# A change to a kernel

A Trainium2 kernel in raw Bass. Each change is traced through the code before it is run; then its result is given, and at the end why.

## The inputs

From the reference program:

~~~python
kernel_name = 'mk_seq_preln_d1_jaxref_r4_b1bb38'
~~~

The reference program's inputs, by name, type and shape:

~~~text
L0_attn_q_x: float32 [4, 2048, 256]
L0_attn_ln1_w: float32 [256]
L0_attn_ln1_b: float32 [256]
L0_attn_wq: float32 [256, 256]
L0_attn_bq: float32 [256]
L0_attn_wk: float32 [256, 256]
L0_attn_bk: float32 [256]
L0_attn_wv: float32 [256, 256]
L0_attn_bv: float32 [256]
L0_attn_wo: float32 [256, 256]
L0_attn_bo: float32 [256]
L0_attn_ln2_w: float32 [256]
L0_attn_ln2_b: float32 [256]
L0_attn_fc_w: float32 [256, 1024]
L0_attn_fc_b: float32 [1024]
L0_attn_proj_w: float32 [1024, 256]
L0_attn_proj_b: float32 [256]
L0_ffn_gate_w: float32 [8, 256]
L0_ffn_gate_b: float32 [8]
L0_ffn_expert_w: float32 [8, 256, 256]
L0_ffn_expert_b: float32 [8, 256]
~~~

## The kernel

This version passes the check below. Parts that the changes do not touch are left out, as marked.

~~~python
import numpy as np
from contextlib import ExitStack
import concourse.bass as bass
from concourse import mybir
BATCH, SEQ, D = 4, 2048, 256
H, HD = 16, 16
MLP = 4 * D
E = 8
TOP = 2
P = 128
NC = D // P
NM = MLP // P
T = 512
SUB = T // P
TILES = BATCH * SEQ // T
PER_BATCH = SEQ // T
RING = 4
XRING = 4
X2RING = 1
SLOTS = 4
NQ = 4
QT = T // NQ
HALF = QT // 2
TB = 2
TA = 2 * TB
BLOCK = TA * H
KG = HALF // (2 * TA)
ROUNDS = 4
TERMS = ((0, 0), (1, 0), (0, 1))
EPS = 1e-5
DEN_EPS = 1e-6
LAG = {"L": 0, "DS": 0, "D1": 0, "X": 0, "DV": 0, "DQ": 0, "DK": 0, "K0": 1, "K1": 1, "VL": 1, "VT": 1, "B0": 1, "Y": 2, "N": 2, "A2": 2, "R": 2, "YB": 2, "SA": 2, "N0": 2,
       "H": 2, "J7": 3, "JA": 3, "XS": 4, "J2": 4, "Z": 4, "E": 4, "F1": 7, "F3": 7, "F4": 7, "FX": 7, "XL": 7, "F2": 7}
FULL = ["L", "XS", "VL", "K0", "M1", "J2", "Y", "M2", "K1", "DS", "M3", "Z", "D1", "N0", "M4", "XL", "X", "J7", "JA", "YB", "E", "VT", "N", "DV", "A2",
        "DQ", "R", "DK", "F1", "H", "F3", "F4", "SA", "B0", "FX", "F2"]
HEAD = ["L", "XS", "VL", "K0", "M1", "J2", "Y", "M2", "K1", "DS", "M3", "Z", "D1", "N0", "M4", "XL", "E", "X", "J7", "JA", "YB", "G", "VT", "N", "DV", "A2",
        "DQ", "R", "DK", "F1", "H", "F3", "F4", "SA", "B0", "FX", "F2"]
def of_round(r):
    return "BC" if r[0] == "M" else r[0], int(r[1]) - 1
def rounds(name):
    out = {}
    for r in range(ROUNDS):
        c, b = {
            "pw_full0": (1, 0), "pw_free0": (1, 0), "pw_full1": (1, 0), "pw_free1": (1, 0), "rest_ready": (2, 0),
            "sa_full0": (0, r % 2 == 0), "sa_free0": (0, r % 2 == 0), "sa_full1": (0, r % 2 == 0), "sa_free1": (0, r % 2 == 0),
            "sc_full": (0, r == 1), "sc_free": (0, r == 1),
            "nd_out": (0, 16 * (r % 2)), "num_in0": (0, 48 * (r == 1)), "num_in1": (0, 48 * (r == ROUNDS - 1)),
        }[name]
        out.update({f"B{r + 1}": int(b), f"C{r + 1}": int(c), f"M{r + 1}": int(b) + int(c)})
    return out
INC = {
    "sa_full0": {"X": 1, "DV": 1, "DK": 1, **rounds("sa_full0")}, "sa_free0": {"X": 1, "DV": 1, "DK": 1, **rounds("sa_free0")},
    "sa_full1": {"X": 1, "DV": 1, "DK": 1, **rounds("sa_full1")}, "sa_free1": {"X": 1, "DV": 1, "DK": 1, **rounds("sa_free1")},
    "sb_full0": {"E": 1, "A2": 1, "F1": 1}, "sb_free0": {"E": 1, "A2": 1, "F1": 1}, "sb_full1": {"E": 1, "A2": 1, "F1": 1}, "sb_free1": {"E": 1, "A2": 1, "F1": 1},
    "pw_full0": {"W1": 1, "WS": 1, "VT": 1, "DQ": 1, "H": 1, "G": 1, **rounds("pw_full0")},
    "pw_free0": {"W1": 1, "WS": 1, "VT": 1, "DQ": 1, "H": 1, "G": 1, **rounds("pw_free0")},
    "pw_full1": {"VT": 1, "DQ": 1, "H": 1, **rounds("pw_full1")},
    "pw_free1": {"VT": 1, "DQ": 1, "H": 1, **rounds("pw_free1")},
    "sc_full": {"B0": 1, **rounds("sc_full")}, "sc_free": {"B0": 1, **rounds("sc_free")},
    "pj_full0": {"J7": 1, "F3": 1, "F2": 1}, "pj_free0": {"JA": 1, "F3": 1, "F2": 1},
    "pj_full1": {"J7": 1, "F3": 1, "F2": 1}, "pj_free1": {"JA": 1, "F3": 1, "F2": 1},
    "x_in": {"L": 16},
    "x2_out": {"XS": 16}, "x2_in": {"XL": 16},
    "var_ready": {"DS": 1, "A2": 1}, "rstd_ready": {"DS": 1, "A2": 1},
# ... lines 65 to 79 left out
    "x_sum": {"P": 1, "FX": 2 * E},
    "choice_ready": {"G": 1}, "chosen_in": {"P": 16, "G": 64},
    "pool_chain": {"YB": 1},
}
PARTS = {"DQ": (0, NC), "DK": (NC, 2 * NC), "DV": (2 * NC, 3 * NC)}
class Place:
    def __init__(self, stage, i, base, rates):
        self.stage, self.i, self.base, self.rates = stage, i, base, rates
        self.t = i - LAG[stage] if stage in LAG else None
    def at(self, name, more=0):
        value = self.base.get(name, 0) + more
        for index, rate in self.rates:
            if rate.get(name, 0):
                value = index * rate[name] + value
        return value
def total(stages):
    out = {}
    for name, by in INC.items():
        out[name] = sum(by.get(s, 0) for s in stages)
    return out
def plus(a, b, times=1):
    return {k: a.get(k, 0) + times * b.get(k, 0) for k in INC}
def walk(eng, run):
    base = total(["P"])
    def stages(names, i, rates):
        nonlocal base
        for s in names:
            run(Place(s, i, base, rates))
            base = plus(base, total([s]))
    def loop(lo, hi, names):
        nonlocal base
        rate = total(names)
        at = base
        with eng.Fori(0, hi - lo) as k:
            stages(names, k + lo, [(k, rate)])
        base = plus(at, rate, hi - lo)
    first = ["L", "DS", "D1", "X", "DV", "DQ", "DK"]
    second = ["K0", "K1", "VL", "VT", "B0"]
    late = ["XS", "J2", "Z", "E"]
    last = ["XL", "F1", "F3", "F4", "FX", "F2"]
    def without(names, *out):
        return [s for s in names if s not in out]
    stages(["DS"], 0, [])
    stages(["L"], 1, [])
    stages(["D1", "W1", "X", "DV", "DQ", "DK"], 0, [])
    stages(["DS", "D1", "VL", "K0", "K1", "X", "DV", "DQ", "DK", "WS", "VT", "B0"], 1, [])
    stages([s.replace("M", "B") for s in without(FULL, "J7", "JA", *late, *last)], 2, [])
    stages(without(FULL, *late, *last), 3, [])
    loop(4, 7, without(FULL, *last))
    at, rate, head = base, total(FULL), total(HEAD)
    epoch = plus(head, rate, PER_BATCH - 1)
    with eng.Fori(0, 2) as e:
        stages(HEAD, e * PER_BATCH + 7, [(e, epoch)])
        with eng.Fori(0, PER_BATCH - 1) as k:
            stages(FULL, e * PER_BATCH + k + 8, [(e, epoch), (k, rate)])
    base = plus(at, epoch, 2)
    stages(HEAD, 15, [])
    stages(without(FULL, *first), 16, [])
    stages(without(FULL, *first, *second), 17, [])
    stages(["XS", "C1", "J2", "C2", "Z", "C3", "C4", "XL", "J7", "JA", "E", "F1", "F3", "F4", "FX", "F2"], 18, [])
    stages(["XS", "J2", "Z", "XL", "E", "G", "F1", "F3", "F4", "FX", "F2"], 19, [])
    loop(20, 23, last)
def build(nc, x, wqkv, wo, fcw, pjw, gw, ew, eb, cols, rows, ident_d, mask_d, out):
    f32 = mybir.dt.float32
    f32r = mybir.dt.float32r
    ALU = mybir.AluOpType
    ACT = mybir.ActivationFunctionType
    AX = mybir.AxisListType.X
    ctx = ExitStack()
    with ctx:
        def sb(name, shape, dt=f32):
            return ctx.enter_context(nc.sbuf_tensor(name, shape, dt))
        def sem(name):
            return ctx.enter_context(nc.semaphore(name))
# ... lines 154 to 160 left out
        NCOL = 4 * NC + 3 * NC + NM
# ... lines 162 to 197 left out
        fqk = sb("fqk", [P, 2 * NC, T])
        kq = sb("kq", [P, 2, 2, H * HALF])
        kd, qd = kq[:, 0], kq[:, 1]
        vb = sb("vb", [P, 2 * NQ * KG, 2 * HD])
        vd = sb("vd", [P, H * HALF])
        am = sb("am", [P, NQ, 512])
        expb, relub = am[:, 0:2], am[:, 2:4]
        nd = sb("nd", [P, NC + 2, T])
        ot = sb("ot", [P, H, QT])
        w_x = nd[:, NC + 1].rearrange("p (c d) -> p c d", c=NC)
        num, den = nd[:, 0:NC], nd[:, NC]
        x1 = sb("x1", [P, SUB, D])
        pb128 = sb("pb128", [P, NC, P])
# ... lines 211 to 219 left out
        choice_i = ctx.enter_context(nc.sbuf_tensor("choice_i", [P, 4], mybir.dt.int32))
        ps = ctx.enter_context(nc.psum_tensor("ps", [P, NQ, 512], f32))
        sa, sb2 = [ps[:, n] for n in range(2)], [ps[:, 2 + n] for n in range(2)]
        pw = [ctx.enter_context(nc.psum_tensor(f"pw{n}", [P, 512], f32))[:, :] for n in range(2)]
        pj = [ctx.enter_context(nc.psum_tensor(f"pj{n}", [P, 512], f32)) for n in range(2)]
        qk_dram = [nc.dram_tensor(f"scratch_{n}", (2, 4 * NQ, D, HALF // 2), f32, kind="Internal").ap() for n in "qk"]
        x2_dram = nc.dram_tensor("scratch_x2", (TILES, P, SUB, D), f32, kind="Internal").ap()
        v_dram = nc.dram_tensor("scratch_v", (D, T), f32, kind="Internal").ap()
        nd_dram = nc.dram_tensor("scratch_nd", (NQ, 2 * HD, H, QT), f32, kind="Internal").ap()
        S = {name: sem(name) for name in INC}
# ... lines 230 to 232 left out
        x0_in = sem("x0_in")
        split_done = sem("split_done")
        x_t = x.rearrange("(n s p) d -> n p s d", s=SUB, p=P)
        out_t = out.rearrange("(n s p) d -> n p s d", s=SUB, p=P)
        block = ctx.enter_context(nc.Block())
        held = sem("held")
        def waiter(eng, own=False):
            def wait(name, value):
                if not isinstance(value, int) or value > 0:
                    eng.wait_ge(S[name], value)
                    if own and not isinstance(value, int):
                        eng.sem_inc(held, 1)
            return wait
        def qk_bank(j):
            return (pw[j], f"pw_full{j}") if j < NC else (sa[j % NC], f"sa_full{j % NC}")
        def more_chosen(eng):
            return eng.value_load(choice_i[0:1, TOP:TOP + 1], min_val=0, max_val=1)
        @block.sync
        def _(sp):
            wait = waiter(sp, own=True)
            sp.dma_start(x_sb[:, 0], x_t[0]).then_inc(x0_in, 16)
            for n, (dst, src) in enumerate([
                (ident[:, :], ident_d), (col[:, :], cols), (w_qkv[:, :, :, :], wqkv), (row[:, :], rows),
                (mask[:, :], mask_d), (w_fc32, fcw), (w_o32, wo), (w_pj32, pjw),
                (w_g[:, :, :], gw),
            ]):
                sp.dma_start(dst, src).then_inc(w_in[n], 16)
            def run(p):
                at = p.at
# ... lines 262 to 269 left out
                if p.stage == "XL":
                    wait("x2_out", at("x2_out"))
                    wait("out_stored", at("out_stored"))
                    sp.dma_start(out_sb[:, :, :], x2_dram[p.t]).then_inc(S["x2_in"], 16)
                if p.stage in ("DQ", "DK"):
                    for n, c in ((0, "q"),) if p.stage == "DQ" else ((1, "k"),):
                        for m in range(NC):
                            wait("f_ready", at("f_ready", m + 1))
                            sp.dma_start(qk_dram[n][p.t % 2].rearrange("u (c p) t -> c p u t", p=P)[m],
                                         fqk[:, NC * n + m].rearrange("p (u t) -> p u t", t=HALF // 2)
                                         ).then_inc(S[f"{c}_out"], 16)
                if p.stage == "VL":
                    wait("v_out", at("v_out"))
                    for u in range(2):
                        wait(f"pw_full{u}", at(f"pw_full{u}"))
                    if isinstance(p.t, int) and p.t == 0:
                        sp.wait_ge(const_done, 4)
                    src = v_dram.rearrange("(h d) (j b v t) -> j b v d h t", d=HD, j=NQ, b=2, v=2)
                    for j in range(NQ):
                        for b in range(2):
                            for v in range(2):
                                sp.dma_start(vd[2 * j + b::2 * NQ].rearrange("p (v h t) -> p v h t", v=2, h=H)[:, v],
# ... lines 292 to 312 left out
                if p.stage == "FX":
                    wait("choice_ready", at("choice_ready"))
                    more = more_chosen(sp)
                    with sp.If(more > 0):
                        with sp.Fori(0, E) as e:
                            sp.wait_ge(S["x_sum"], at("x_sum", 2 * e))
                            sp.sem_inc(held, 1)
                            sp.dma_start(w_x, ew[:, e]).then_inc(S["xw_in"], 16)
                            sp.dma_start(b_e[:, TOP], eb[:, e]).then_inc(S["xw_in"], 16)
                    with sp.Else():
                        sp.sem_inc(S["xw_in"], 32 * E)
                if p.stage == "F2":
                    for u in range(2):
                        wait(f"pj_free{u}", at(f"pj_free{u}", 1))
                    sp.dma_start(out_t[p.t], out_sb[:, :, :]).then_inc(S["out_stored"], 16)
            walk(sp, run)
            sp.wait_ge(S["out_stored"], 16 * (TILES + 1))
        @block.gpsimd
        def _(pool):
            wait = waiter(pool)
            nc.gpsimd.memset(mhalf[:, :], -0.5).then_inc(const_done, 1)
            nc.gpsimd.memset(vd[:, :], 0.0).then_inc(const_done, 1)
            nc.gpsimd.memset(vb[:, :, :], 1.0).then_inc(const_done, 1)
            nc.gpsimd.memset(held_act[:, :], 0.0).then_inc(const_done, 1)
            nc.gpsimd.memset(zero[:, :], 0.0).then_inc(const_done, 1)
            for j in range(NQ):
                nc.gpsimd.memset(den_eps[32 * j:32 * (j + 1)], DEN_EPS).then_inc(const_done, 1)
                pool.wait_ge(const_done, 6 + 2 * j)
                nc.gpsimd.memset(den_eps[32 * j:32 * j + HD], 0.0).then_inc(const_done, 1)
            pool.wait_ge(const_done, 5 + 2 * NQ)
            pool.wait_ge(w_in[3], 16)
            pool.sem_inc(S["s_ready"], 1)
            pool.sem_inc(S["acc_ready"], 1)
            pool.sem_inc(S["out_stored"], 16)
            for name in ("x_mm", "x_ge", "x_sum"):
                pool.sem_inc(S[name], 1)
            pool.sem_inc(S["xw_in"], 16)
            pool.sem_inc(S["chosen_in"], 16)
            def rows_of(lo):
                return row[:, lo:lo + D].unsqueeze(1).broadcast_to([P, SUB, D])
            def run(p):
                at = p.at
                if p.stage == "DS":
                    wait("var_ready", at("var_ready", 1))
                    nc.gpsimd.tensor_tensor(rs1[:, p.t % RING], var2[:, :, :],
                                            mhalf[:, :].rearrange("p (a s) -> p a s", a=2), ALU.pow).then_inc(S["rstd_ready"], 1)
                if p.stage == "YB":
                    wait("y_ready", at("y_ready"))
                    for u in range(2):
                        wait(f"pj_free{u}", at(f"pj_free{u}"))
                    nc.gpsimd.tensor_tensor(x1[:, :, :], x1[:, :, :], rows_of(0), ALU.add).then_inc(S["yb_ready"], 1)
                    slot = x_sb[:, p.t % XRING]
                    nc.gpsimd.tensor_tensor(slot, slot, rows_of(D), ALU.add).then_inc(S["pool_chain"], 1)
                if p.stage == "A2":
                    wait("var_ready", at("var_ready", 1))
                    nc.gpsimd.tensor_tensor(rs[:, :], var2[:, 0], mhalf[:, 0:SUB], ALU.pow).then_inc(S["rstd_ready"], 1)
                if p.stage == "SA":
                    slot = x_sb[:, p.t % XRING]
                    wait("h_ready", at("h_ready"))
                    wait("acc_ready", at("acc_ready"))
                    wait("pool_chain", at("pool_chain"))
                    pool.sem_inc(held, 1)
                    nc.gpsimd.tensor_tensor(slot, slot, x1[:, :, :], ALU.add).then_inc(S["s_ready"], 1)
                if p.stage == "J2":
                    wait("varz_ready", at("varz_ready", 1))
                    nc.gpsimd.tensor_tensor(rsz[:, :], varz[:, :], mhalf[:, 0:SUB], ALU.pow).then_inc(S["rstdz_ready"], 1)
            walk(pool, run)
        @block.scalar
        def _(act):
            wait = waiter(act)
            act.wait_ge(fold_done, 1)
            act.wait_ge(const_done, 5 + 2 * NQ)
            def run(p):
                at = p.at
                if p.stage == "X":
                    wait("rest_ready", at("rest_ready"))
                    wait("acc_ready", at("acc_ready"))
                    for c in range(NC):
                        wait(f"sa_full{c}", at(f"sa_full{c}", 1))
# ... lines 392 to 446 left out
                if p.stage == "G":
# ... lines 448 to 453 left out
                    for n in range(TOP):
                        e = act.value_load(choice_i[0:1, n:n + 1], min_val=0, max_val=E - 1)
                        act.dma_start(w_e[:, n], ew[:, e]).then_inc(S["chosen_in"], 16)
                        act.dma_start(b_e[:, n], eb[:, e]).then_inc(S["chosen_in"], 16)
                if p.stage in ("F1", "F3"):
                    if p.stage == "F3":
                        nc.scalar.activation(held_act[:, 1:2], held_act[:, 0:1], ACT.Gelu)
                    e = 0 if p.stage == "F1" else 1
                    if e == 0:
                        wait("v_out", at("v_out"))
                    wait("chosen_in", at("chosen_in"))
                    wait("acc_ready", at("acc_ready", -NC * e))
                    for m in range(NC):
                        name, bank = (("sb", sb2[m]), ("pj", pj[m][:, :]))[e]
                        wait(f"{name}_full{m}", at(f"{name}_full{m}", 1))
                        nc.scalar.activation((ge, ge3)[e][:, m], bank, ACT.Gelu,
                                             bias=b_e[:, e, m:m + 1]).then_inc(S[f"{name}_free{m}"], 1)
                if p.stage == "FX":
                    more = more_chosen(act)
                    with act.If(more > 0):
                        wait("acc_ready", at("acc_ready"))
                        wait("v_out", at("v_out"))
                        with act.Fori(0, E) as e:
                            for m in range(NC):
                                act.wait_ge(S["x_mm"], at("x_mm", 2 * e + m + 1))
                                nc.scalar.activation(ge[:, m], pj[m][:, :], ACT.Gelu,
                                                     bias=b_e[:, TOP, m:m + 1]).then_inc(S["x_ge"], 1)
                    with act.Else():
                        act.sem_inc(S["x_ge"], 2 * E)
            walk(act, run)
        @block.vector
        def _(dve):
            wait = waiter(dve)
            def run(p):
                at = p.at
                links = [0]
                def link(ins):
                    links[0] += 1
                    ins.then_inc(S["dve_chain"], 1)
                    wait("dve_chain", at("dve_chain", links[0]))
                def transposed(*banks):
                    for name in banks:
                        wait(name, at(name))
                def hold():
                    nc.vector.memset(held_at[:, :], 0.0)
                def stats(src, into):
                    hold()
                    for s in range(SUB):
                        last = nc.vector.bn_stats(stat[:, s], src[:, s])
                    link(last)
                    hold()
                    for s in range(SUB):
                        last = nc.vector.bn_aggr(into[:, s], stat[:, s])
                    link(last)
                def normed(dst, src, mean, rstd):
                    for s in range(SUB):
                        last = nc.vector.tensor_scalar(dst[:, s], src[:, s], mean(s), rstd(s), ALU.subtract, ALU.mult)
                    return last
                if p.stage in ("DS", "D1", "Y"):
                    slot = p.t % XRING
                    m1 = mv1[:, p.t % RING]
                    r1 = rs1[:, p.t % RING]
                if p.stage == "DS":
                    if isinstance(p.t, int) and p.t == 0:
                        dve.wait_ge(x0_in, 16)
                    wait("x_in", at("x_in"))
                    stats(x_sb[:, slot], mv)
                    nc.vector.tensor_copy(m1, mv[:, :, :])
                    nc.vector.tensor_scalar(var2[:, 0], mv[:, :, 1], 1.0 + EPS, EPS * EPS, ALU.mult, ALU.add)
                    nc.vector.tensor_scalar(var2[:, 1], mv[:, :, 1], EPS, None, ALU.add).then_inc(S["var_ready"], 1)
                if p.stage == "D1":
                    wait("rstd_ready", at("rstd_ready"))
                    transposed("sa_full0", "sa_full1")
                    normed(xhat, x_sb[:, slot], lambda s: m1[:, s, 0:1], lambda s: r1[:, 0, s:s + 1]).then_inc(S["xhat_ready"], 1)
                if p.stage == "W1":
                    dve.wait_ge(w_in[1], 16)
                    dve.wait_ge(const_done, 4)
                    wait("pw_full0", at("pw_full0", 1))
                    nc.vector.tensor_tensor(b_qkv, b_qkv, pw[0][:, 0:3 * NC], ALU.add).then_inc(S["pw_free0"], 1)
# ... lines 533 to 538 left out
                    nc.vector.tensor_tensor(b_fc, b_fc, pw[0][:, 0:NM], ALU.add).then_inc(S["pw_free0"], 1)
# ... lines 540 to 551 left out
                if p.stage in ("DQ", "DK"):
                    c = p.stage[1].lower()
                    wait(f"{c}_out", at(f"{c}_out"))
                    for j in range(*PARTS[p.stage]):
# ... lines 556 to 558 left out
                        nc.vector.scalar_tensor_tensor(fqk[:, j], expb[:, j % 2], 1.0, relub[:, j % 2],
                                                       ALU.min, ALU.add).then_inc(S["f_ready"], 1)
                def masked():
                    wait("sc_full", at("sc_full", 1))
                    for j in range(NQ):
                        last = nc.vector.tensor_tensor(am[:, j].rearrange("p (k n) -> p k n", n=BLOCK),
                                                       ps[:, j].rearrange("p (k n) -> p k n", n=BLOCK),
                                                       mask[:, 0:BLOCK].unsqueeze(1).broadcast_to([P, KG, BLOCK]), ALU.mult)
                    last.then_inc(S["sc_free"], 1)
                if p.stage == "B0":
                    wait("f_ready", at("f_ready"))
                    masked()
                elif p.stage[0] in "BCM":
                    parts, r = of_round(p.stage)
                    for u in range(2):
                        if "C" in parts:
                            m = 2 * r + u
                            wait(f"pw_free{u}", at(f"pw_free{u}", 1))
                            nc.vector.tensor_tensor(hidden[:, m % SLOTS, 1], gelub[:, u], hidden[:, m % SLOTS, 0].bitcast(f32),
                                                    ALU.subtract).then_inc(S["rest_ready"], 1)
# ... lines 579 to 585 left out
                def divided(half):
                    def part(tile):
                        return tile.rearrange("p c (j b t) -> p c j b t", j=NQ, b=2)[:, :, :, half]
                    d = part(nd[:, NC:NC + 1])[:, 0]
                    wait(f"num_in{half}", at(f"num_in{half}"))
                    link(nc.vector.reciprocal(d, d))
                    for c in range(NC):
                        n = part(num)[:, c]
                        last = nc.vector.tensor_tensor(n, n, d, ALU.mult)
                    link(last)
# ... lines 596 to 618 left out
                if p.stage == "JA":
# ... lines 620 to 623 left out
                    for u in range(2):
                        wait(f"pj_full{u}", at(f"pj_full{u}"))
                        nc.vector.tensor_tensor(x2[:, 2 * u:2 * u + 2], pj[u][:, :].rearrange("p (s d) -> p s d", d=D),
                                                x_sb[:, p.t % XRING, 2 * u:2 * u + 2], ALU.add).then_inc(S[f"pj_free{u}"], 1)
                if p.stage == "J2":
                    x2 = x2_sb[:, p.t % X2RING]
                    for u in range(2):
                        wait(f"pj_free{u}", at(f"pj_free{u}"))
                    stats(x2, mvz)
                    nc.vector.tensor_scalar(varz[:, :], mvz[:, :, 1], EPS, None, ALU.add).then_inc(S["varz_ready"], 1)
                if p.stage == "Z":
                    x2 = x2_sb[:, p.t % X2RING]
                    wait("rstdz_ready", at("rstdz_ready"))
                    transposed("pw_full0", "pw_full1")
                    normed(z, x2, lambda s: mvz[:, s, 0:1], lambda s: rsz[:, s:s + 1]).then_inc(S["z_ready"], 1)
                if p.stage == "G":
                    for c in range(NC):
                        wait(f"sb_free{c}", at(f"sb_free{c}"))
                    link(nc.vector.reduce_sum(gs[:, 0:NC], pooled[:, :, :], AX))
                    for c in range(NC):
                        last = nc.vector.tensor_copy(pb128[:, c], gs[:, c:c + 1].broadcast_to([P, P]))
                    last.then_inc(S["pool_ready"], 1)
                    wait("pw_full0", at("pw_full0", 1))
                    link(nc.vector.scalar_tensor_tensor(g8[:, LOGIT], pw[0][:, 0:E], 1.0 / SEQ, row[:, 2 * D:2 * D + E],
                                                        ALU.mult, ALU.add))
                    nc.vector.memset(held_at[:, :], 0.0).then_inc(S["pw_free0"], 1)
                    link(nc.vector.max(g8[:, TOP8], g8[:, LOGIT]))
                    nc.vector.tensor_scalar(g8[:, SHIFTED], g8[:, LOGIT], g8[:, TOP8, 0:1], None,
# ... lines 652 to 670 left out
                        last = nc.vector.scalar_tensor_tensor(g8[:, ONE + n], g8[:, RANK], g8[:, RANK8, n:n + 1],
                                                              g8[:, GATE], ALU.is_equal, ALU.mult)
                    link(last)
                    nc.vector.reduce_sum(gtop[:, :], g8[:, ONE:ONE + TOP], AX).then_inc(S["gate_ready"], 1)
                if p.stage == "F1":
                    wait("gate_ready", at("gate_ready"))
                    for m in range(NC):
                        wait(f"sb_free{m}", at(f"sb_free{m}", 1))
                        nc.vector.tensor_scalar(acc[:, m], ge[:, m], gtop[:, 0:1], None, ALU.mult).then_inc(S["acc_ready"], 1)
                if p.stage == "F4":
                    for m in range(NC):
                        wait(f"pj_free{m}", at(f"pj_free{m}"))
                        wait("acc_ready", at("acc_ready", m))
                        nc.vector.scalar_tensor_tensor(acc[:, m], ge3[:, m], gtop[:, 1:2], acc[:, m],
                                                       ALU.mult, ALU.add).then_inc(S["acc_ready"], 1)
                if p.stage == "FX":
                    more = more_chosen(dve)
                    with dve.If(more > 0):
                        with dve.Fori(0, E) as e:
                            for m in range(NC):
                                dve.wait_ge(S["x_ge"], at("x_ge", 2 * e + m + 1))
                                nc.vector.scalar_tensor_tensor(acc[:, m], ge[:, m], g8[:, REST, bass.ds(e, 1)], acc[:, m],
                                                               ALU.mult, ALU.add).then_inc(S["x_sum"], 1)
                    with dve.Else():
                        dve.sem_inc(S["x_sum"], 2 * E)
                if p.stage == "F2":
                    wait("x2_in", at("x2_in"))
                    for u in range(2):
                        wait(f"pj_full{u}", at(f"pj_full{u}", 1))
                        o = out_sb[:, 2 * u:2 * u + 2]
                        nc.vector.tensor_tensor(o, pj[u][:, :].rearrange("p (s d) -> p s d", d=D), o,
                                                ALU.add).then_inc(S[f"pj_free{u}"], 1)
            walk(dve, run)
        @block.tensor
        def _(pe):
            wait = waiter(pe)
            for n in range(3):
                pe.wait_ge(w_in[n], 16)
            features_copied = []
            def run(p):
                at = p.at
                def empty(name, *more):
                    for c in range(2):
                        wait(f"{name}_free{c}", at(f"{name}_free{c}", *more))
                def transposed(bank, src, c):
                    for s in range(SUB):
                        last = nc.tensor.transpose(bank[:, P * s:P * (s + 1)], src[:, s, P * c:P * (c + 1)], ident[:, :])
                    return last
                def transposes(name, banks, src):
                    for c in range(NC):
                        wait(f"{name}_free{c}", at(f"{name}_free{c}"))
                        transposed(banks[c], src, c).then_inc(S[f"{name}_full{c}"], 1)
                def expert(bank, w, m):
                    for c in range(NC):
                        last = nc.tensor.matmul(bank, w[:, c, P * m:P * (m + 1)], zT[:, p.t % RING, c],
                                                start=(c == 0), stop=(c == NC - 1))
                    return last
# ... lines 728 to 765 left out
                def scores(b):
                    wait("sc_free", at("sc_free"))
                    for k in range(KG):
                        for v in range(2):
                            for j in range(NQ):
                                rows = slice(32 * j, 32 * j + HD)
                                cols = slice(BLOCK * KG * v + k, BLOCK * KG * (v + 1), KG)
                                last = nc.tensor.matmul(ps[BLOCK * v:BLOCK * (v + 1), j, BLOCK * k:BLOCK * (k + 1)],
                                                        kd[rows, b, cols], qd[rows, b, cols], start=True, stop=True)
                    last.then_inc(S["sc_full"], 1)
                def weighted(b):
                    wait("sc_free", at("sc_free"))
                    pe.sem_inc(held, 1)
                    for k in range(KG):
                        for v in range(2):
                            rows = slice(BLOCK * v, BLOCK * (v + 1))
                            cols = slice(BLOCK * k, BLOCK * (k + 1))
                            for j in range(NQ):
                                last = nc.tensor.matmul(sa[v][32 * j:32 * j + 32, cols], vb[rows, KG * (2 * j + b) + k],
                                                        am[rows, j, cols], start=True, stop=True)
                            if k == KG - 1:
                                last.then_inc(S[f"sa_full{v}"], 1)
                def down(m):
                    for u in range(2):
                        if m == 0:
                            wait(f"pj_free{u}", at(f"pj_free{u}"))
                    for n, (a, b) in enumerate(TERMS):
                        for u in range(2):
                            for s in range(2):
                                lo = P * (2 * u + s)
                                end = m == NM - 1 and n == len(TERMS) - 1 and s == 1
                                last = nc.tensor.matmul(pj[u][:, D * s:D * (s + 1)], hidden[:, m % SLOTS, a, lo:lo + P], w_pj[:, b, m],
                                                        start=(m == 0 and n == 0 and s == 0), stop=end)
                            if end:
                                last.then_inc(S[f"pj_full{u}"], 1)
                def up(m):
                    bank = m % 2
                    wait(f"pw_free{bank}", at(f"pw_free{bank}"))
                    if m == 0:
                        wait("h_round", at("h_round"))
                        for c in range(NC):
                            wait(f"pw_free{c}", at(f"pw_free{c}"))
                    order = [(a, b, c) for a, cb in ((0, (0, 1)), (1, (0,))) for c in range(NC) for b in cb]
                    for n, (a, b, c) in enumerate(order):
                        last = nc.tensor.matmul(pw[bank], w_fc[:, b, c, P * m:P * (m + 1)], hT[:, a, c],
                                                start=(n == 0), stop=(n == len(order) - 1))
                    last.then_inc(S[f"pw_full{bank}"], 1)
# ... lines 813 to 837 left out
                        wait("rest_ready", at("rest_ready", 1))
                        down(2 * r)
                if p.stage == "J7":
                    wait("rest_ready", at("rest_ready"))
                    down(NM - 1)
                if p.stage == "A2":
                    if isinstance(p.t, int) and p.t == 0:
                        pe.wait_ge(split_done, 6)
                    wait("attnT_ready", at("attnT_ready"))
                    for u in range(2):
                        wait(f"sb_free{u}", at(f"sb_free{u}"))
                        for s in range(2):
                            for c in range(NC):
# ... lines 851 to 862 left out
                if p.stage == "G":
                    wait("pool_ready", at("pool_ready", 1))
                    wait("pw_free0", at("pw_free0"))
                    for c in range(NC):
                        last = nc.tensor.matmul(pw[0][:, 0:E], pb128[:, c], w_g[:, c], start=(c == 0), stop=(c == NC - 1))
                    last.then_inc(S["pw_full0"], 1)
                if p.stage in ("F1", "F3"):
                    wait("chosen_in", at("chosen_in"))
                    e, name, banks = (0, "sb", sb2) if p.stage == "F1" else (1, "pj", [bank[:, :] for bank in pj])
                    for m in range(NC):
                        wait(f"{name}_free{m}", at(f"{name}_free{m}"))
                        expert(banks[m], w_e[:, e], m).then_inc(S[f"{name}_full{m}"], 1)
                if p.stage == "FX":
                    more = more_chosen(pe)
                    with pe.If(more > 0):
                        empty("pj")
                        pe.sem_inc(held, 1)
                        with pe.Fori(0, E) as e:
                            pe.wait_ge(S["xw_in"], at("xw_in", 32 * e + 32))
                            pe.wait_ge(S["x_sum"], at("x_sum", 2 * e))
                            for m in range(NC):
                                expert(pj[m][:, :], w_x, m).then_inc(S["x_mm"], 1)
                        wait("x_sum", at("x_sum", 2 * E))
                    with pe.Else():
                        pe.sem_inc(S["x_mm"], 2 * E)
                if p.stage == "F2":
                    wait("acc_ready", at("acc_ready"))
                    for u in range(2):
                        wait(f"pj_free{u}", at(f"pj_free{u}"))
                        for s in range(2):
                            for m in range(NC):
                                lo = P * (2 * u + s)
                                last = nc.tensor.transpose(pj[u][:, D * s + P * m:D * s + P * (m + 1)],
                                                           acc[:, m, lo:lo + P], ident[:, :])
                        last.then_inc(S[f"pj_full{u}"], 1)
            walk(pe, run)
def kernel(**inputs):
    import concourse.bacc as bacc
    from concourse.bass_utils import run_bass_kernel_spmd
    get = {k.replace("L0_", ""): np.asarray(v) for k, v in inputs.items()}
    def chunks(w):
        return np.moveaxis(w.reshape(-1, P, *w.shape[1:]), 1, 0)
    def heads_inner(w):
        return np.swapaxes(w.reshape(*w.shape[:-1], H, HD), -1, -2).reshape(w.shape)
    arrays = {
        "x": get["attn_q_x"].reshape(BATCH * SEQ, D),
        "wqkv": np.stack([chunks(heads_inner(get["attn_wq"])), chunks(heads_inner(get["attn_wk"])), chunks(get["attn_wv"])], 1),
        "wo": chunks(get["attn_wo"].reshape(H, HD, D).transpose(1, 0, 2).reshape(D, D)),
        "fcw": chunks(get["attn_fc_w"]),
        "pjw": chunks(get["attn_proj_w"]),
        "gw": chunks(get["ffn_gate_w"].T),
        "ew": np.stack([chunks(w.T) for w in get["ffn_expert_w"]], 1),
        "eb": np.stack([chunks(b) for b in get["ffn_expert_b"]], 1),
        "cols": np.concatenate([chunks(heads_inner(get[n]) if n in ("attn_bq", "attn_bk") else get[n]) for n in (
            "attn_ln1_w", "attn_ln1_b", "attn_ln2_w", "attn_ln2_b", "attn_bq", "attn_bk", "attn_bv", "attn_fc_b")], 1),
        "rows": np.tile(np.concatenate([get["attn_bo"], get["attn_proj_b"], get["ffn_gate_b"],
                                         np.arange(E, 0, -1, dtype=np.float32)])[None], (P, 1)),
        "ident": np.eye(P, dtype=np.float32),
        "mask": (np.arange(P)[:, None] % (2 * TB) == np.arange(P)[None] % (2 * TB)).astype(np.float32),
    }
    nc = bacc.Bacc("TRN2", target_bir_lowering=False, num_devices=1)
    maps, args = {}, []
    for name, a in arrays.items():
        a = np.ascontiguousarray(a)
        maps[f"in_{name}"] = a
        args.append(nc.dram_tensor(f"in_{name}", a.shape, mybir.dt.from_np(a.dtype), kind="ExternalInput").ap())
    out = nc.dram_tensor("out", (BATCH * SEQ, D), mybir.dt.float32, kind="ExternalOutput").ap()
    build(nc, *args, out)
    r = run_bass_kernel_spmd(nc, [maps], core_ids=[0])
    return r.results[0]["out"].reshape(BATCH, SEQ, D)
~~~

## The check

Each version is built for the chip and then run in the instruction-level simulator with its race detector on. The run must end, and the outputs must be finite and agree with the reference within bounds. A version can fail by a data race, a semaphore race, a deadlock, NaN or inf, wrong values, a read of memory that it has not written, or a refusal by the build. The simulator fills memory that was never written with NaN and refuses most reads of bytes that still belong to an earlier tile.

## Change 1, to the kernel above

~~~diff
--- before.py
+++ after.py
@@ -29,12 +29,38 @@
 TERMS = ((0, 0), (1, 0), (0, 1))
 EPS = 1e-5
 DEN_EPS = 1e-6
-LAG = {"L": 0, "DS": 0, "D1": 0, "X": 0, "DV": 0, "DQ": 0, "DK": 0, "K0": 1, "K1": 1, "VL": 1, "VT": 1, "B0": 1, "Y": 2, "N": 2, "A2": 2, "R": 2, "YB": 2, "SA": 2, "N0": 2,
-       "H": 2, "J7": 3, "JA": 3, "XS": 4, "J2": 4, "Z": 4, "E": 4, "F1": 7, "F3": 7, "F4": 7, "FX": 7, "XL": 7, "F2": 7}
-FULL = ["L", "XS", "VL", "K0", "M1", "J2", "Y", "M2", "K1", "DS", "M3", "Z", "D1", "N0", "M4", "XL", "X", "J7", "JA", "YB", "E", "VT", "N", "DV", "A2",
-        "DQ", "R", "DK", "F1", "H", "F3", "F4", "SA", "B0", "FX", "F2"]
-HEAD = ["L", "XS", "VL", "K0", "M1", "J2", "Y", "M2", "K1", "DS", "M3", "Z", "D1", "N0", "M4", "XL", "E", "X", "J7", "JA", "YB", "G", "VT", "N", "DV", "A2",
-        "DQ", "R", "DK", "F1", "H", "F3", "F4", "SA", "B0", "FX", "F2"]
+LAG = {"L": 0, "DS": 0, "D1": 0, "X": 0, "DV": 0, "DQ": 0, "DK": 0, "K0": 1, "K1": 1, "VL": 1, "VT": 1, "B0": 1,
+       "Y": 2, "YB": 2, "N0": 2, "N": 2, "A2": 2, "R": 2, "SA": 2, "H": 2, "J7": 3, "JA": 3, "XS": 4, "J2": 4, "Z": 4, "E": 4,
+       "XL": 7, "F1": 7, "F3": 7, "F4": 7, "FX": 7, "F2": 7}
+TAIL = ["DV", "DQ", "DK", "A2", "F1", "R", "F3", "F4", "SA", "H", "B0", "FX", "F2"]
+HEAD_TAIL = ["XL", "E", "X", "J7", "JA", "YB", "G", "VT", "N", *TAIL]
+FULL_TAIL = ["XL", "X", "J7", "JA", "YB", "E", "VT", "N", *TAIL]
+MERGED = ["L", "XS", "VL", "K0", "M1", "J2", "Y", "M2", "K1", "DS", "Z", "M3", "D1", "M4", "N0"]
+EARLY = ["L", "VL", "K0", "M1", "Y", "M2", "K1", "DS", "M3", "D1", "M4", "N0", "X", "J7", "JA", "YB", "VT", "N",
+         "DV", "DQ", "A2", "R", "DK", "SA", "B0", "H"]
+def experts(t):
+    return [f"F1:{t}", f"F3:{t}", f"F4:{t}", f"FX:{t}"]
+def iterations():
+    yield 0, ["DS:0", "L:1", "D1", "W1", "X", "DV", "DQ", "DK"]
+    yield 1, ["DS", "D1", "VL", "K0", "K1", "X", "DV", "DQ", "DK", "L:2", "WS", "VT", "B0"]
+    yield 2, ["VL", "K0", "DS", "D1", "Y", "B1", "X", "DV", "B2", "K1", "DQ", "B3", "B4", "N0", "VT", "DK", "YB", "N",
+              "A2", "R", "SA", "B0", "H"]
+    yield 3, EARLY
+    for i in range(4, 7):
+        yield i, [
+            s for t in EARLY for s in {"L": ["L", "XS"], "Y": ["J2", "Y"], "M3": ["Z", "M3"], "YB": ["YB", "E"]}.get(t, [t])]
+    for i in range(7, TILES):
+        yield i, MERGED + (HEAD_TAIL if i % PER_BATCH == PER_BATCH - 1 else FULL_TAIL)
+    yield 16, ["XS", "VL", "K0", "M1", "J2", "Y", "M2", "K1", "Z", "M3", "M4", "N0", "XL", "J7", "JA", "YB", "E", "VT", "N",
+               "F1", "F3", "F4", "A2", "R", "SA", "B0", "H", "FX", "F2"]
+    yield 17, ["XS", "M1", "J2", "Y", "M2", "Z", "M3", "M4", "N0", "XL", "J7", "JA", "YB", "E", "N",
+               "F1", "F3", "F4", "A2", "R", "SA", "H", "FX", "F2"]
+    yield 18, ["XS", "C1", "J2", "C2", "Z", "C3", "C4", "XL:11", "J7", "JA", "E", "XS:15", "J2:15", "F1:11", "Z:15", "F3:11",
+               "F4:11", "FX:11", "E:15", "F2:11", "G:15", "XL:12"]
+    yield 19, experts(12)
+    for t in range(13, TILES):
+        yield t + 7, [f"F1:{t}", f"F2:{t - 1}", f"XL:{t}", *experts(t)[1:]]
+    yield 23, ["F2:15"]
 def of_round(r):
     return "BC" if r[0] == "M" else r[0], int(r[1]) - 1
 def rounds(name):
@@ -51,11 +77,11 @@
 INC = {
     "sa_full0": {"X": 1, "DV": 1, "DK": 1, **rounds("sa_full0")}, "sa_free0": {"X": 1, "DV": 1, "DK": 1, **rounds("sa_free0")},
     "sa_full1": {"X": 1, "DV": 1, "DK": 1, **rounds("sa_full1")}, "sa_free1": {"X": 1, "DV": 1, "DK": 1, **rounds("sa_free1")},
-    "sb_full0": {"E": 1, "A2": 1, "F1": 1}, "sb_free0": {"E": 1, "A2": 1, "F1": 1}, "sb_full1": {"E": 1, "A2": 1, "F1": 1}, "sb_free1": {"E": 1, "A2": 1, "F1": 1},
-    "pw_full0": {"W1": 1, "WS": 1, "VT": 1, "DQ": 1, "H": 1, "G": 1, **rounds("pw_full0")},
-    "pw_free0": {"W1": 1, "WS": 1, "VT": 1, "DQ": 1, "H": 1, "G": 1, **rounds("pw_free0")},
-    "pw_full1": {"VT": 1, "DQ": 1, "H": 1, **rounds("pw_full1")},
-    "pw_free1": {"VT": 1, "DQ": 1, "H": 1, **rounds("pw_free1")},
+    "sb_full0": {"E": 1, "A2": 1}, "sb_free0": {"E": 1, "A2": 1}, "sb_full1": {"E": 1, "A2": 1}, "sb_free1": {"E": 1, "A2": 1},
+    "pw_full0": {"W1": 1, "WS": 1, "VT": 1, "DQ": 1, "F1": 1, "H": 1, "G": 1, **rounds("pw_full0")},
+    "pw_free0": {"W1": 1, "WS": 1, "VT": 1, "DQ": 1, "F1": 1, "H": 1, "G": 1, **rounds("pw_free0")},
+    "pw_full1": {"VT": 1, "DQ": 1, "F1": 1, "H": 1, **rounds("pw_full1")},
+    "pw_free1": {"VT": 1, "DQ": 1, "F1": 1, "H": 1, **rounds("pw_free1")},
     "sc_full": {"B0": 1, **rounds("sc_full")}, "sc_free": {"B0": 1, **rounds("sc_free")},
     "pj_full0": {"J7": 1, "F3": 1, "F2": 1}, "pj_free0": {"JA": 1, "F3": 1, "F2": 1},
     "pj_full1": {"J7": 1, "F3": 1, "F2": 1}, "pj_free1": {"JA": 1, "F3": 1, "F2": 1},
@@ -83,62 +109,20 @@
 }
 PARTS = {"DQ": (0, NC), "DK": (NC, 2 * NC), "DV": (2 * NC, 3 * NC)}
 class Place:
-    def __init__(self, stage, i, base, rates):
-        self.stage, self.i, self.base, self.rates = stage, i, base, rates
-        self.t = i - LAG[stage] if stage in LAG else None
+    def __init__(self, name, i, base, names):
+        self.stage, _, t = name.partition(":")
+        self.i, self.base = i, base
+        self.t = int(t) if t else i - LAG[self.stage] if self.stage in LAG else None
+        self.sum_pending = self.stage in ("F1", "F2") and names[0].startswith("F1") and names[1].startswith("F2")
     def at(self, name, more=0):
-        value = self.base.get(name, 0) + more
-        for index, rate in self.rates:
-            if rate.get(name, 0):
-                value = index * rate[name] + value
-        return value
-def total(stages):
-    out = {}
-    for name, by in INC.items():
-        out[name] = sum(by.get(s, 0) for s in stages)
-    return out
-def plus(a, b, times=1):
-    return {k: a.get(k, 0) + times * b.get(k, 0) for k in INC}
-def walk(eng, run):
-    base = total(["P"])
-    def stages(names, i, rates):
-        nonlocal base
-        for s in names:
-            run(Place(s, i, base, rates))
-            base = plus(base, total([s]))
-    def loop(lo, hi, names):
-        nonlocal base
-        rate = total(names)
-        at = base
-        with eng.Fori(0, hi - lo) as k:
-            stages(names, k + lo, [(k, rate)])
-        base = plus(at, rate, hi - lo)
-    first = ["L", "DS", "D1", "X", "DV", "DQ", "DK"]
-    second = ["K0", "K1", "VL", "VT", "B0"]
-    late = ["XS", "J2", "Z", "E"]
-    last = ["XL", "F1", "F3", "F4", "FX", "F2"]
-    def without(names, *out):
-        return [s for s in names if s not in out]
-    stages(["DS"], 0, [])
-    stages(["L"], 1, [])
-    stages(["D1", "W1", "X", "DV", "DQ", "DK"], 0, [])
-    stages(["DS", "D1", "VL", "K0", "K1", "X", "DV", "DQ", "DK", "WS", "VT", "B0"], 1, [])
-    stages([s.replace("M", "B") for s in without(FULL, "J7", "JA", *late, *last)], 2, [])
-    stages(without(FULL, *late, *last), 3, [])
-    loop(4, 7, without(FULL, *last))
-    at, rate, head = base, total(FULL), total(HEAD)
-    epoch = plus(head, rate, PER_BATCH - 1)
-    with eng.Fori(0, 2) as e:
-        stages(HEAD, e * PER_BATCH + 7, [(e, epoch)])
-        with eng.Fori(0, PER_BATCH - 1) as k:
-            stages(FULL, e * PER_BATCH + k + 8, [(e, epoch), (k, rate)])
-    base = plus(at, epoch, 2)
-    stages(HEAD, 15, [])
-    stages(without(FULL, *first), 16, [])
-    stages(without(FULL, *first, *second), 17, [])
-    stages(["XS", "C1", "J2", "C2", "Z", "C3", "C4", "XL", "J7", "JA", "E", "F1", "F3", "F4", "FX", "F2"], 18, [])
-    stages(["XS", "J2", "Z", "XL", "E", "G", "F1", "F3", "F4", "FX", "F2"], 19, [])
-    loop(20, 23, last)
+        return self.base[name] + more
+def walk(run):
+    base = {name: by.get("P", 0) for name, by in INC.items()}
+    for i, names in iterations():
+        for name in names:
+            place = Place(name, i, base, names)
+            run(place)
+            base = {sem: value + INC[sem].get(place.stage, 0) for sem, value in base.items()}
 def build(nc, x, wqkv, wo, fcw, pjw, gw, ew, eb, cols, rows, ident_d, mask_d, out):
     f32 = mybir.dt.float32
     f32r = mybir.dt.float32r
@@ -236,12 +220,10 @@
         out_t = out.rearrange("(n s p) d -> n p s d", s=SUB, p=P)
         block = ctx.enter_context(nc.Block())
         held = sem("held")
-        def waiter(eng, own=False):
+        def waiter(eng):
             def wait(name, value):
-                if not isinstance(value, int) or value > 0:
+                if value > 0:
                     eng.wait_ge(S[name], value)
-                    if own and not isinstance(value, int):
-                        eng.sem_inc(held, 1)
             return wait
         def qk_bank(j):
             return (pw[j], f"pw_full{j}") if j < NC else (sa[j % NC], f"sa_full{j % NC}")
@@ -249,7 +231,7 @@
             return eng.value_load(choice_i[0:1, TOP:TOP + 1], min_val=0, max_val=1)
         @block.sync
         def _(sp):
-            wait = waiter(sp, own=True)
+            wait = waiter(sp)
             sp.dma_start(x_sb[:, 0], x_t[0]).then_inc(x0_in, 16)
             for n, (dst, src) in enumerate([
                 (ident[:, :], ident_d), (col[:, :], cols), (w_qkv[:, :, :, :], wqkv), (row[:, :], rows),
@@ -282,7 +264,7 @@
                     wait("v_out", at("v_out"))
                     for u in range(2):
                         wait(f"pw_full{u}", at(f"pw_full{u}"))
-                    if isinstance(p.t, int) and p.t == 0:
+                    if p.t == 0:
                         sp.wait_ge(const_done, 4)
                     src = v_dram.rearrange("(h d) (j b v t) -> j b v d h t", d=HD, j=NQ, b=2, v=2)
                     for j in range(NQ):
@@ -325,7 +307,7 @@
                     for u in range(2):
                         wait(f"pj_free{u}", at(f"pj_free{u}", 1))
                     sp.dma_start(out_t[p.t], out_sb[:, :, :]).then_inc(S["out_stored"], 16)
-            walk(sp, run)
+            walk(run)
             sp.wait_ge(S["out_stored"], 16 * (TILES + 1))
         @block.gpsimd
         def _(pool):
@@ -376,7 +358,7 @@
                 if p.stage == "J2":
                     wait("varz_ready", at("varz_ready", 1))
                     nc.gpsimd.tensor_tensor(rsz[:, :], varz[:, :], mhalf[:, 0:SUB], ALU.pow).then_inc(S["rstdz_ready"], 1)
-            walk(pool, run)
+            walk(run)
         @block.scalar
         def _(act):
             wait = waiter(act)
@@ -464,7 +446,7 @@
                     wait("chosen_in", at("chosen_in"))
                     wait("acc_ready", at("acc_ready", -NC * e))
                     for m in range(NC):
-                        name, bank = (("sb", sb2[m]), ("pj", pj[m][:, :]))[e]
+                        name, bank = (("pw", pw[m]), ("pj", pj[m][:, :]))[e]
                         wait(f"{name}_full{m}", at(f"{name}_full{m}", 1))
                         nc.scalar.activation((ge, ge3)[e][:, m], bank, ACT.Gelu,
                                              bias=b_e[:, e, m:m + 1]).then_inc(S[f"{name}_free{m}"], 1)
@@ -480,7 +462,7 @@
                                                      bias=b_e[:, TOP, m:m + 1]).then_inc(S["x_ge"], 1)
                     with act.Else():
                         act.sem_inc(S["x_ge"], 2 * E)
-            walk(act, run)
+            walk(run)
         @block.vector
         def _(dve):
             wait = waiter(dve)
@@ -514,7 +496,7 @@
                     m1 = mv1[:, p.t % RING]
                     r1 = rs1[:, p.t % RING]
                 if p.stage == "DS":
-                    if isinstance(p.t, int) and p.t == 0:
+                    if p.t == 0:
                         dve.wait_ge(x0_in, 16)
                     wait("x_in", at("x_in"))
                     stats(x_sb[:, slot], mv)
@@ -634,7 +616,7 @@
                 if p.stage == "Z":
                     x2 = x2_sb[:, p.t % X2RING]
                     wait("rstdz_ready", at("rstdz_ready"))
-                    transposed("pw_full0", "pw_full1")
+                    transposed("pw_full0", "pw_full1", "sb_full0", "sb_full1")
                     normed(z, x2, lambda s: mvz[:, s, 0:1], lambda s: rsz[:, s:s + 1]).then_inc(S["z_ready"], 1)
                 if p.stage == "G":
                     for c in range(NC):
@@ -674,8 +656,10 @@
                     nc.vector.reduce_sum(gtop[:, :], g8[:, ONE:ONE + TOP], AX).then_inc(S["gate_ready"], 1)
                 if p.stage == "F1":
                     wait("gate_ready", at("gate_ready"))
+                    for u in range(2):
+                        wait(f"pj_full{u}", at(f"pj_full{u}", int(p.sum_pending)))
                     for m in range(NC):
-                        wait(f"sb_free{m}", at(f"sb_free{m}", 1))
+                        wait(f"pw_free{m}", at(f"pw_free{m}", 1))
                         nc.vector.tensor_scalar(acc[:, m], ge[:, m], gtop[:, 0:1], None, ALU.mult).then_inc(S["acc_ready"], 1)
                 if p.stage == "F4":
                     for m in range(NC):
@@ -700,7 +684,7 @@
                         o = out_sb[:, 2 * u:2 * u + 2]
                         nc.vector.tensor_tensor(o, pj[u][:, :].rearrange("p (s d) -> p s d", d=D), o,
                                                 ALU.add).then_inc(S[f"pj_free{u}"], 1)
-            walk(dve, run)
+            walk(run)
         @block.tensor
         def _(pe):
             wait = waiter(pe)
@@ -775,7 +759,6 @@
                     last.then_inc(S["sc_full"], 1)
                 def weighted(b):
                     wait("sc_free", at("sc_free"))
-                    pe.sem_inc(held, 1)
                     for k in range(KG):
                         for v in range(2):
                             rows = slice(BLOCK * v, BLOCK * (v + 1))
@@ -841,7 +824,7 @@
                     wait("rest_ready", at("rest_ready"))
                     down(NM - 1)
                 if p.stage == "A2":
-                    if isinstance(p.t, int) and p.t == 0:
+                    if p.t == 0:
                         pe.wait_ge(split_done, 6)
                     wait("attnT_ready", at("attnT_ready"))
                     for u in range(2):
@@ -868,7 +851,7 @@
                     last.then_inc(S["pw_full0"], 1)
                 if p.stage in ("F1", "F3"):
                     wait("chosen_in", at("chosen_in"))
-                    e, name, banks = (0, "sb", sb2) if p.stage == "F1" else (1, "pj", [bank[:, :] for bank in pj])
+                    e, name, banks = (0, "pw", pw) if p.stage == "F1" else (1, "pj", [bank[:, :] for bank in pj])
                     for m in range(NC):
                         wait(f"{name}_free{m}", at(f"{name}_free{m}"))
                         expert(banks[m], w_e[:, e], m).then_inc(S[f"{name}_full{m}"], 1)
@@ -886,7 +869,7 @@
                     with pe.Else():
                         pe.sem_inc(S["x_mm"], 2 * E)
                 if p.stage == "F2":
-                    wait("acc_ready", at("acc_ready"))
+                    wait("acc_ready", at("acc_ready", -NC if p.sum_pending else 0))
                     for u in range(2):
                         wait(f"pj_free{u}", at(f"pj_free{u}"))
                         for s in range(2):
@@ -895,7 +878,7 @@
                                 last = nc.tensor.transpose(pj[u][:, D * s + P * m:D * s + P * (m + 1)],
                                                            acc[:, m, lo:lo + P], ident[:, :])
                         last.then_inc(S[f"pj_full{u}"], 1)
-            walk(pe, run)
+            walk(run)
 def kernel(**inputs):
     import concourse.bacc as bacc
     from concourse.bass_utils import run_bass_kernel_spmd
~~~

### Trace

1. The diff, in order.
 - `LAG` is reordered with the same values. `FULL`/`HEAD` become `MERGED`, `EARLY`, `TAIL` and a generator `iterations()`; iteration 2 gets its own hand order.
 - `INC`: F1 leaves `sb_full/free` and joins `pw_full/free` 0 and 1.
 - `Place` takes names such as `F1:12` and adds `sum_pending`; `at` returns plain integers.
 - `walk` is fully unrolled; `waiter` loses `own`, and `held` increments go there and in `weighted`.
 - ACT and PE F1 use `pw`. DVE F1 waits `pj_full` and `pw_free`. Z also waits `sb_full0/1`.
 - PE F2 waits `acc_ready` minus NC when `sum_pending`.

2. Counting. `base` starts from the P entries and adds `INC[sem].get(place.stage, 0)` after each stage, the suffix being stripped by `partition`. Every engine walks the same list. `B1..B4`, `C1..C4`, `M1..M4` all have keys from `rounds`. In iteration 23 the list is `["F2:15"]`; `names[0].startswith("F1")` is false, so `names[1]` is never indexed. The counts are consistent.

3. F1 in `pw`. PE waits `pw_free{m}` at base, writes and increments `pw_full{m}`; ACT waits `pw_full{m}` +1, reads and increments `pw_free{m}`; DVE waits `pw_free{m}` +1 before `ge`. INC gives one per bank. The next user, H, G or the next F1, counts F1 in its base. This matches.

4. Does the tail pipeline break `acc`? Iteration 20 is F1:13, F2:12, XL:13, F3:13, F4:13, FX:13. PE F2:12 has a base that includes F1:13's NC increments and subtracts NC, so it waits for F4:12. DVE F1:13 waits `pj_full` +1, which is F2:12's transposes, before writing `acc`. PE reaches those transposes after filling `pw` for F1:13, which needs nothing from DVE F1:13. No cycle; the read of `acc` precedes the overwrite. When the extra experts run, PE's FX ends by waiting `x_sum`, so F2:12 also reads finished sums.

5. `out_sb` there: XL:12 closes iteration 18, F2:12 uses it in 20, and XL:13 follows with a base of `out_stored` that includes F2:12. XL:15 is in iteration 22 and F2:15 in 23. Ordered.

6. `zT` with RING 4: iteration 18 writes slot 2 (E:14), and slot 3 by E:15 after F1:11, F3:11 and FX:11, the readers of slot 3, on PE. `z`: Z:15 waits `sb_full` at base, which counts E:14's transposes. `mvz` is DVE's own, and J2:15's `stats` waits `dve_chain` behind Z:14 before it rewrites it; `rsz` for 15 is written only after `varz_ready` from J2:15, behind Z:14 on DVE. These close. G's middle DVE lines are left out, so its waits before `choice_i` cannot be checked.

7. Loads at the start: L:1 is in iteration 0, L:2 at the end of iteration 1, L:3 in iteration 3. Could L:2's increments satisfy DS:1's `x_in` 16? SP passes DQ and DK of iteration 1 first, which wait on `f_ready` produced by DVE after DS:1. L:2 is therefore issued later. Closed.

8. Now iteration 2's order: `"VL","K0","DS","D1","Y","B1","X","DV","B2","K1","DQ","B3","B4"`. What does each round do? `sc_full`/`sc_free` have a B entry at `r == 1`, so B2 performs `scores` and `masked`. `sa_full` has entries at even r, so B1 and B3 perform `weighted`. `num_in0` comes at round 2 and `num_in1` at round 4: half 0 is weighted in B1, half 1 in B3.

9. The buffer between B2 and B3 is `am`. `masked()` writes `am[:, j]` for j = 0..3, and `weighted` reads `am[rows, j, cols]` for the same j. The alias line is `expb, relub = am[:, 0:2], am[:, 2:4]`. DQ's DVE part reads `expb[:, j % 2]` and `relub[:, j % 2]` for j = 0, 1, so DQ must fill all four pages of `am` with exp and relu features first (the producing ACT lines are left out). In the old `FULL`, nothing of the D family stood between M2 and M3 except DS, D1 standing after M3; DQ and DK came after M4. `EARLY` and `MERGED` keep that. Iteration 2 alone puts DQ between B2 and B3.

10. Could something save half 1's masked scores? DVE's `masked` in B2 fills `am`, then `sc_free` rises. PE does DQ's matmuls into `pw0`, `pw1`, raising `pw_full`, then goes on to B3. ACT, on `pw_full`, writes `expb`/`relub`. PE's `weighted` waits `sc_free` at base, met since B2; the `sa` banks it writes were last used before DQ. No printed wait makes B3 follow ACT's DQ writes, and none can make those writes wait for B3: an ACT wait for B3's `sa_full` would exceed DQ's base, and PE issues B3 only after the DQ matmuls.

11. So ACT's writes to `am` and PE's reads of `am` in B3 have no order in the printed lines. The Trainium skill's overview says engines run in parallel and are ordered only by semaphores. Even if a hidden PE wait ordered B3 after DQ, B3 would multiply feature values in place of masked scores, and half 1 of tile 0 would come out wrong. Either way the content is lost.

12. Is DV harmless where it stands, between B1 and B2? B1's read of `am` precedes it and B2 rewrites `am` wholly. DK follows B4. Only DQ falls inside the live range.

13. The removed `held` increments followed register-valued waits or a wait in `weighted`; with integer values the wait itself remains. They carried no data order.

14. Weighing: the new tail pipeline, F1's bank move and the early loads hold. The DQ between B2 and B3 in iteration 2 overwrites live `am` pages across ACT and PE with no semaphore. A race detector should report this before outputs are compared; wrong values is the second possibility, if an unseen wait orders the pair. The forecast is a data race.

Verdict before the run: it fails with a data race (chance of passing: 10 in 100).

### Result

The version failed with a data race.

~~~text
RaceCondition: Single-core race (core 0)
WRITE(am) without proper synchronization with prior op WRITE(am) which is DVE instruction #84, but this WRITE is only synchronized with DVE instructions through #79.
Prior Instruction I-4568 : DVE TensorTensor wait:S[sc_full]>=2 out=[dt.float32@am_set:[[2048, 128], [1, 512]]] in=[dt.float32@ps_set:[[2048, 128], [1, 512]], dt.float32@mask_set:[[128, 128], [0, 8], [1, 64]]] op=AluOpType.mult 
Current Instruction I-2232 : ACT Activation wait:S[f_ready]>=7 out=[dt.float32@am_set:[[2048, 128], [1, 512]]] in=[dt.float32@pw0_set:[[512, 128], [1, 512]], dt.float32@col_set+8:[[22, 128], [1, 1]], 1, 0] func=ActivationFunctionType.Exp 
~~~

## Trying a fix

Steps 9 to 11 found it. DVE instruction #84, waiting `sc_full>=2`, is B2's `masked()` writing `am`; the ACT `Exp` reading `pw0`, waiting `f_ready>=7`, is DQ's first. DQ must follow B3, the last reader; after B4 matches the other schedules.

~~~diff
--- before.py
+++ after.py
@@ -44,5 +44,5 @@
     yield 0, ["DS:0", "L:1", "D1", "W1", "X", "DV", "DQ", "DK"]
     yield 1, ["DS", "D1", "VL", "K0", "K1", "X", "DV", "DQ", "DK", "L:2", "WS", "VT", "B0"]
-    yield 2, ["VL", "K0", "DS", "D1", "Y", "B1", "X", "DV", "B2", "K1", "DQ", "B3", "B4", "N0", "VT", "DK", "YB", "N",
+    yield 2, ["VL", "K0", "DS", "D1", "Y", "B1", "X", "DV", "B2", "K1", "B3", "B4", "DQ", "N0", "VT", "DK", "YB", "N",
               "A2", "R", "SA", "B0", "H"]
     yield 3, EARLY
~~~

PE now waits `sc_free` for B3 and issues its `am` reads before DQ's matmuls, so ACT's `pw_full` wait orders its writes after both DVE's masking and PE's reads. The stage multiset is unchanged and all engines walk one list, so later counts stay equal. The remaining risk is a second race hidden by this one, in the reordered N0, SA, H or DV, whose lines are partly left out. A pass is more likely than not. Chance of passing: 77 in 100.

The patched version passed the check.

The run confirms that the move alone removes the race; the patched version was not run on a chip. It cures the fault and gives up DQ's place ahead of B3 and B4, though by its counts B4 is not a reader of `am`. "DQ must follow B3" is too strong: separate pages for `expb` and `relub` would do. That the Exp is "DQ's first" fits its `pw0` input, which `qk_bank` gives to j = 0; that it has a `pw_full` wait rests on left-out ACT lines.

## Why change 1 failed

A buffer with two names that several engines use needs a semaphore path from each use under one name to another engine's next write under the other. For `am` the alias line makes this rule. In the passing kernel DQ came after M4 and X, and ACT's X waits `sa_full`, which PE raises after M3's matmuls. Iteration 2 of change 1 put X before B2 and DQ between B2 and B3, so X's wait no longer covered B2's masking or B3's reads. A chip could go wrong too: the Trainium skill's page "Trainium Architecture — The Big Picture" states that engines run in parallel and synchronize only through semaphores.

The trace in hindsight. The forecast was right. Steps 9 to 11 decided it. Step 11 named ACT's write against PE's read; the message names an earlier pair of the same overlap, ACT's write against DVE's masking write, which step 10 did not ask about. Three claims go too far. Step 10 calls B3's `sc_free` wait met since B2, but PE can reach it before DVE has masked. Step 10 also says that no wait can make ACT's writes wait for B3. A wait may ask for more than the base, as X's `at(f"sa_full{c}", 1)` does, and no printed line makes PE need ACT's DQ writes before it finishes B3, so such a wait could be met. Step 11 says that with B3 after DQ the masked scores are lost either way; if Exp writes before the masking, the scores survive and the features are lost instead. Steps 9 and 10 rested partly on the left-out ACT lines of DQ, and the message confirms an Exp into `am` without that order. The failing run stopped at the race, so wrong values in B3 were never observed. The patched version keeps the tail pipeline, F1's bank move and the early loads, and its pass bears out step 14 on those three.

To carry over. When stages are reordered by hand, check for each buffer with two names that no stage writing it under one name falls between the write and the last read under the other, and that a path through semaphores leads from each use under one name to another engine's next write under the other.
